# A change to a kernel

A Trainium2 kernel in raw Bass. Each change is traced through the code before it is run; then its result is given, and at the end why.

## The inputs

From the reference program:

~~~python
kernel_name = 'mk_xattn_ffn_d2_seqx_r8_0dfbd4'
~~~

The reference program's inputs, by name, type and shape:

~~~text
x: float32 [4, 256, 256]
ctx_2048: float32 [4, 256, 256]
L0_ffn_router_w: float32 [32, 256]
L0_ffn_router_b: float32 [32]
L0_ffn_gate_w: float32 [32, 192, 256]
L0_ffn_up_w: float32 [32, 192, 256]
L0_ffn_down_w: float32 [32, 256, 192]
L0_ffn_shared_gate_w: float32 [192, 256]
L0_ffn_shared_up_w: float32 [192, 256]
L0_ffn_shared_down_w: float32 [256, 192]
L1_xattn_gamma: float32 []
L1_ffn_gate_w: float32 [8, 256]
L1_ffn_w1: float32 [8, 176, 256]
L1_ffn_w2: float32 [8, 176, 256]
L1_ffn_w3: float32 [8, 256, 176]
L1_ffn_sw1: float32 [352, 256]
L1_ffn_sw2: float32 [352, 256]
L1_ffn_sw3: float32 [256, 352]
~~~

## The kernel

This version passes the check below. Parts that the changes do not touch are left out, as marked.

~~~python
from contextlib import ExitStack
import numpy as np
import concourse.bass as bass
from concourse import mybir
ALU = mybir.AluOpType
ACT = mybir.ActivationFunctionType
AX = mybir.AxisListType
F32 = mybir.dt.float32
F16 = mybir.dt.float16
BF16 = mybir.dt.bfloat16
I32 = mybir.dt.int32
U32 = mybir.dt.uint32
P = 128
LN_EPS = 1e-5
FP8_MAX = 448.0
ACT_EPS = 1e-4
W_EPS = 1e-6
ROUTED_SCALE = 1.8
BUFS = 4
EARLY = 9
HEAD = 32
class Moe:
    def __init__(self, name, E, K, half, shared, n_tok, unroll):
        self.name, self.E, self.K, self.J, self.S = name, E, K, half, shared
        most = (n_tok * K + (P - 1) * E) // P
        self.unroll = unroll
        self.tiles = -(-most // unroll) * unroll
        self.gu = 2 * 2 * 2 * half
def mk_xattn_ffn(nc, x, ctx, ctxT, router_w0, router_b0, w_gu0, w_dn0, gamma, router_w1, w_gu1, w_dn1, out):
    NT, _, H = x.shape
    C = H // P
    n_tok = NT * P
    NB = ctx.shape[0]
    HPT = P // HEAD
    nheads = NT * HPT
    SCALE = float(HEAD) ** -0.5
    L0 = Moe("m0", router_w0.shape[2], 4, w_dn0.shape[0], 1, n_tok, 16)
    L1 = Moe("m1", router_w1.shape[2], 2, w_dn1.shape[0], 2, n_tok, 8)
    for L in (L0, L1):
        L.stride = L.gu + 2 * H
    with ExitStack() as es:
        def sb(name, shape, dt=F32):
            return es.enter_context(nc.sbuf_tensor(name, shape, dt))
        def sem(name):
            return es.enter_context(nc.semaphore(name))
        bank = [es.enter_context(nc.psum_tensor(f"bank{i}", [P, 512], F32)) for i in range(8)]
        W_COLS = (L0.S + L0.E) * L0.stride
# ... lines 48 to 86 left out
        def routed(name, shape_of, dt=F32, rows=P):
            flat = sb(name, [rows, max(int(np.prod(shape_of(L))) for L in (L0, L1))], dt)
            for L in (L0, L1):
                shape = shape_of(L)
                v = flat[:, 0:int(np.prod(shape))]
                small[L.name][name] = v.rearrange("p (t k) -> p t k", t=shape[0]) if len(shape) == 2 else v
        routed("lg", lambda L: (NT, L.E))
        routed("m16", lambda L: (NT, L.E), BF16)
# ... lines 95 to 102 left out
        for n in ("cnt", "ntc", "endc"):
            routed(n, lambda L: (1,))
        routed("ntr", lambda L: (P,), BF16)
        routed("cmp", lambda L: (L.tiles,), BF16)
        routed("startb", lambda L: (L.E,))
        routed("tab", lambda L: (L.tiles,), U32)
        routed("te", lambda L: (L.tiles,), rows=1)
        routed("etab", lambda L: (L.tiles,), I32, rows=1)
        nm = sb("att_nm", [P, 4, 2])
        def part(at, cols):
            return arena[:, at:at + cols], at + cols
        LATE = 4
        late0 = (W_COLS // L0.stride - LATE) * L0.stride
        at = late0
        v_c, at = part(at, NB * C * H)
        c_c, at = part(at, NB * C * H)
        wq, at = part(at, NB * C * H // 2)
        assert at <= W_COLS
        wq = wq.bitcast(BF16).rearrange("p (b k n) -> p b k n", b=NB, k=C)
        v_x = xn[:].rearrange("p t h -> p (t h)")
        qx = ysb[:].rearrange("p s h -> p (s h)").bitcast(BF16)
        xqT = xg[:].rearrange("p s h -> p (s h)").bitcast(BF16).rearrange("p (t k m) -> p t k m", t=NT, k=C)
        L1_SCRATCH_AT, BACK_AT = 24000, 30000
        RS = {}
        for L, at in ((L0, late0), (L1, L1_SCRATCH_AT)):
            d = {}
            n = NT * L.K * L.E
            d["oh"], at0 = part(at, n)
            d["pr"], at0 = part(at0, n)
            d["base"], at0 = part(at0, NT * L.E)
            d["pos1"], at = part(at, NT * L.K * P // 2)
            d["til1"], at = part(at, NT * L.K * L.tiles // 2)
            at = max(at, at0)
            last = -(-(W_COLS - at) // L0.stride)
            d["xT"], at = part(at, NT * H)
            d["last"] = last
            d["xT"] = d["xT"].rearrange("p (t c m) -> p t c m", t=NT, c=C)
            d["oh"] = d["oh"].rearrange("p (t k e) -> p t k e", t=NT, k=L.K)
            d["pr"] = d["pr"].rearrange("p (t k e) -> p t k e", t=NT, k=L.K)
            d["base"] = d["base"].rearrange("p (t e) -> p t e", t=NT)
            d["pos1"] = d["pos1"].bitcast(F16).rearrange("p (a m) -> p a m", m=P)
            d["til1"] = d["til1"].bitcast(F16).rearrange("p (a m) -> p a m", m=L.tiles)
            assert at <= W_COLS
            RS[L.name] = d
        at = 0
        _, at = part(at, (L1.S + L1.E) * L1.stride)
        vT, at = part(at, NB * C * H)
        vT = vT.rearrange("p (b k n) -> p b k n", b=NB, k=C)
        k_sb, at = part(at, NT * H)
        k_sb = k_sb.rearrange("p (t n) -> p t n", t=NT)
        pr_sb, at = part(at, 4 * 2 * H)
        pT_sb, at = part(at, 2 * HPT * 2 * H)
        pr_sb = pr_sb.rearrange("p (b q k) -> p b q k", b=4, q=2)
        pT_sb = pT_sb.rearrange("p (b k q) -> p b k q", b=2 * HPT, k=2)
        inv_sb, at = part(at, H)
        att_sb, at = part(at, H)
        assert at <= L1_SCRATCH_AT
        c_x, at1 = part((L0.S + 2 * EARLY) * L0.stride, NT * H)
        assert at1 <= (L0.S + 3 * EARLY) * L0.stride
        back_rows = {}
        at = BACK_AT
        for L in (L0, L1):
            r, _ = part(at, NT * L.K * H)
            back_rows[L.name] = r.rearrange("p (t k h) -> p t k h", t=NT, k=L.K)
            assert at + NT * L.K * H <= W_COLS
        xn_d = {L.name: nc.dram_tensor(L.name + "_xn", (n_tok, H), F32, kind="Internal").ap() for L in (L0, L1)}
        ys_d = {L.name: nc.dram_tensor(L.name + "_ys", (L.tiles * P, H), F32, kind="Internal").ap() for L in (L0, L1)}
        batch_in = [sem(f"batch_in{b}") for b in range(NB)]
        ctxT_in = sem("ctxT_in")
        kv_in = [sem(f"kv_in{b}") for b in range(NB)]
        q_ready = sem("q_ready")
        small_in = sem("small_in")
        w_shared, w_early, w_late, w1_in = sem("w_shared"), sem("w_early"), sem("w_late"), sem("w1_in")
        consts = sem("consts")
        dve_step = sem("dve_step")
        pool_step = sem("pool_step")
        amc_ready, amcT_done, diag_ready, amb_done = (sem(n) for n in ("amc_ready", "amcT_done", "diag_ready", "amb_done"))
        c_mag, wq_ready, xq_ready, xqT_done, xqT_sb, xp_done, x1_ready = (
            sem(n) for n in ("c_mag", "wq_ready", "xq_ready", "xqT_done", "xqT_sb", "xp_done", "x1_ready"))
        rows_back = [sem(f"rows_back{t}") for t in range(NT)]
        rows_in = {L0.name: 16 * L0.K, L1.name: 16 * (L0.K + L1.K)}
        M = {}
        for L in (L0, L1):
            m = {n: sem(f"{L.name}_{n}") for n in (
                "xn_ready xn_stored rt_T rt_Tsb logits exp_in exp_out mask counts ntiles starts "
                "cmp owner table_e onehots tokens table idx_col idx_seen t_done xT_copied g_done "
                "sg_ready h_ready ht_done hT_copied d_done y_copied ").split()}
            m["xg_in"] = [sem(f"{L.name}_xg_in{i}") for i in range(BUFS)]
            m["y_stored"] = [sem(f"{L.name}_y_stored{i}") for i in range(BUFS)]
            m["early"] = {n: sem(f"{L.name}_early_{n}") for n in
                          "g_done evacuated h_ready ht_done hT_copied d_done y_copied added".split()}
            m["after"] = {n: sem(f"{L.name}_after_{n}") for n in
                          "g_done evacuated h_ready ht_done hT_copied d_done added".split()}
            M[L.name] = m
        x2_ready, s_done, nm_ready, p_raw, p_ready, tp_done, pT_ready, av_done, x3_ready = (
            sem(n) for n in ("x2_ready", "s_done", "nm_ready", "p_raw", "p_ready", "tp_done", "pT_ready", "av_done", "x3_ready"))
        inv_ready, att_ready = sem("inv_ready"), sem("att_ready")
        stats_ready, rstd_ready = sem("stats_ready"), sem("rstd_ready")
        out_ready, stored = sem("out_ready"), sem("stored")
        block = es.enter_context(nc.Block())
        def turns(eng, L, turn):
            n = L.tiles // L.unroll
            turn(0, 0, True, False)
            with eng.Fori(1, n - 1) as g:
                turn(g * L.unroll, g, False, False)
            turn((n - 1) * L.unroll, n - 1, False, True)
        every = {L.name: [(i, t) for i in range(L.S) for t in range(NT)] for L in (L0, L1)}
        n_early = {"m0": 5, "m1": 2}
        n_mid = {"m0": 3, "m1": 3}
        early_work = {n: every[n][:n_early[n]] for n in every}
        after_work = {n: every[n][n_early[n]:] for n in every}
        def inverse_deviation(engine, link, tiles, scale):
            a, b = tiles[0], tiles[-1] + 1
            h, r, w = ve[:, a:b], rstd[:, a:b], nt[:, a:b]
            link(engine.tensor_scalar(h, mv[:, a:b, 1], LN_EPS, -0.5 / scale ** 2, ALU.add, ALU.mult))
            link(engine.tensor_scalar(r.bitcast(I32), h.bitcast(I32), -0.5, float(0x5F3759DF - 2 ** 30 - 2 ** 22),
                                      ALU.mult, ALU.add))
            for _ in range(3):
                link(engine.tensor_tensor(w, h, r, ALU.mult))
                link(engine.tensor_tensor(w, w, r, ALU.mult))
                if engine is nc.vector:
                    link(engine.scalar_tensor_tensor(out=r, in0=w, scalar=1.5, in1=r, op0=ALU.add, op1=ALU.mult))
                else:
                    link(engine.tensor_scalar(w, w, 1.5, None, ALU.add))
                    link(engine.tensor_tensor(r, w, r, ALU.mult))
        by_pool = {5: ((4, 5), SCALE), 12: ((0, 1), 1.0), 14: ((6, 7), SCALE), 20: ((2, 3), 1.0), 28: ((4, 5), 1.0)}
        @block.sync
        def _(sp):
            for t in range(0, NT, 2):
                sp.dma_start(x_sb[:, t:t + 2, :], x[t:t + 2].rearrange("t p h -> p t h")).then_inc(batch_in[t // 2], 16)
            n0 = L0.S + L0.E
            def experts(L, a, b, w_gu, w_dn, done):
                w = arena[:, a * L.stride:b * L.stride].rearrange("p (e c) -> p e c", c=L.stride)
                sp.dma_start(w[:, :, 0:L.gu], w_gu[:, a:b, :]).then_inc(done, 16)
                sp.dma_start(w[0:L.J, :, L.gu:L.stride], w_dn[:, a:b, :]).then_inc(done, 16)
            def store_xn(L):
                m = M[L.name]
                sp.wait_ge(m["xn_ready"], NT)
                sp.dma_start(xn_d[L.name].rearrange("(t p) h -> p t h", p=P), xn[:]).then_inc(m["xn_stored"], 16)
            def store_tiles(L):
                m = M[L.name]
                def turn(base, group, first, last):
                    for j in range(L.unroll):
                        sp.wait_ge(m["y_copied"], base + j + 1)
                        b = j % BUFS
                        sp.dma_start(ys_d[L.name][bass.ds((base + j) * P, P), :], ysb[:, b, :]).then_inc(m["y_stored"][b], 16)
                turns(sp, L, turn)
                for b in range(BUFS):
                    sp.wait_ge(m["y_stored"][b], 16 * (L.tiles // BUFS))
            sp.wait_ge(ctxT_in, 16)
            experts(L0, 0, L0.S, w_gu0, w_dn0, w_shared)
            for i, a in enumerate(range(L0.S, n0 - LATE, EARLY)):
                if i == 2:
                    sp.wait_ge(xq_ready, 2)
                experts(L0, a, min(a + EARLY, n0 - LATE), w_gu0, w_dn0, w_early)
            store_xn(L0)
            last = RS["m0"]["last"]
            sp.wait_ge(M["m0"]["table"], 1)
            experts(L0, n0 - LATE, n0 - last, w_gu0, w_dn0, w_late)
            sp.wait_ge(M["m0"]["early"]["g_done"], n_early["m0"])
            sp.wait_ge(M["m0"]["after"]["g_done"], n_mid["m0"])
            experts(L0, n0 - last, n0, w_gu0, w_dn0, w_late)
            store_tiles(L0)
            sp.wait_ge(M["m0"]["d_done"], L0.tiles)
            for b in range(NB):
                sp.dma_start(k_sb[:, 2 * b:2 * b + 2, :], ctx[b].rearrange("(k p) n -> p k n", p=P)).then_inc(kv_in[b], 16)
                sp.dma_start(vT[:, b], ctxT[b].rearrange("(k p) n -> p k n", p=P)).then_inc(kv_in[b], 16)
            for t in range(NT):
                sp.wait_ge(rows_back[t], rows_in["m0"])
            cuts = [(L1.S + L1.E) * i // 3 for i in range(4)]
            for i in range(3):
                experts(L1, cuts[i], cuts[i + 1], w_gu1, w_dn1, w1_in)
            store_xn(L1)
            store_tiles(L1)
            for t in range(NT):
                sp.wait_ge(out_ready, t + 1)
                sp.dma_start(out[t], x_sb[:, t, :]).then_inc(stored, 16)
            sp.wait_ge(stored, 16 * NT)
        @block.gpsimd
        def _(pool):
            step = [0]
            def link(ins):
                step[0] += 1
                ins.then_inc(pool_step, 1)
                pool.wait_ge(pool_step, step[0])
            link(nc.gpsimd.memset(ident[:], 0.0))
            link(nc.gpsimd.memset(ident16[:], 0.0))
            link(nc.gpsimd.memset(ones16[:], 1.0))
            link(nc.gpsimd.memset(ones32[:], 1.0))
            for i in (ident, ident16):
                nc.gpsimd.affine_select(out=i[:], in_=i[:], compare_op=ALU.not_equal, fill=1.0, base=0,
                                        pattern=[[-1, P]], channel_multiplier=1).then_inc(consts, 1)
            nc.gpsimd.affine_select(out=tri16[:], in_=ones16[:], compare_op=ALU.is_gt, fill=0.0, base=0,
                                    pattern=[[1, P]], channel_multiplier=-1).then_inc(consts, 1)
            nc.gpsimd.affine_select(out=tri_in16[:], in_=ones16[:], compare_op=ALU.is_ge, fill=0.0, base=0,
                                    pattern=[[1, P]], channel_multiplier=-1).then_inc(consts, 1)
            for buf, pattern, rows in ((iota16, [[1, P]], 0), (iota_e, [[1, L0.E]], 0), (thr, [[P, NT]], 0),
                                       (tokid, [[P, NT]], 1)):
                nc.gpsimd.iota(buf[:], pattern, base=0, channel_multiplier=rows,
                               allow_small_or_imprecise_dtypes=True).then_inc(consts, 1)
            pool.wait_ge(c_mag, 1)
            link(nc.gpsimd.tensor_tensor(v_c, v_c, c_c, ALU.add))
            nc.gpsimd.tensor_tensor(wq.rearrange("p b k n -> p (b k n)"), v_c, c_c, ALU.subtract).then_inc(wq_ready, 1)
            def early_shared(L):
                q, work = M[L.name]["early"], early_work[L.name]
                for n in range(len(work) + 1):
                    if n < len(work):
                        pool.wait_ge(q["evacuated"], n + 1)
                        if n >= 2:
                            pool.wait_ge(q["ht_done"], n - 1)
                        nc.gpsimd.tensor_tensor(hh[:, n % 2, 0:2 * L.J], sg[:, n % 2, 0:2 * L.J], up[:, n % 2, 0:2 * L.J],
                                                ALU.mult).then_inc(q["h_ready"], 1)
                    if n >= 1:
                        t = work[n - 1][1]
                        pool.wait_ge(q["y_copied"], n)
                        nc.gpsimd.tensor_tensor(x_sb[:, t, :], x_sb[:, t, :], ysb[:, (n - 1) % 2, :],
                                                ALU.add).then_inc(q["added"], 1)
            def gathers(L):
                m, d = M[L.name], small[L.name]
                pool.wait_ge(m["xn_stored"], 16)
                pool.wait_ge(m["table"], 1)
                def turn(base, group, first, last):
                    for j in range(L.unroll):
                        s, b = base + j, j % BUFS
                        if not first or j >= BUFS:
                            pool.wait_ge(m["t_done"], s - BUFS + 1)
                        nc.gpsimd.tensor_copy(gidx[:, b:b + 1], d["tab"][:, bass.ds(s, 1)]).then_inc(m["idx_col"], 1)
                        pool.wait_ge(m["idx_col"], s + 1)
                        pool.sem_inc(m["idx_seen"], 1)
                        nc.gpsimd.indirect_dma_start(
                            out=xg[:, b, :], out_offset=None, in_=xn_d[L.name],
                            in_offset=bass.IndirectOffsetOnAxis(ap=gidx[:, b:b + 1], axis=0)).then_inc(m["xg_in"][b], 16)
                turns(pool, L, turn)
            def gather_back(L):
                m, d = M[L.name], small[L.name]
                for b in range(BUFS):
                    pool.wait_ge(m["y_stored"][b], 16 * (L.tiles // BUFS))
                for t in range(NT):
                    for k in range(L.K):
                        nc.gpsimd.indirect_dma_start(
                            out=back_rows[L.name][:, t, k, :], out_offset=None, in_=ys_d[L.name],
                            in_offset=bass.IndirectOffsetOnAxis(ap=d["back"][:, t, k:k + 1], axis=0)
                        ).then_inc(rows_back[t], 16)
            early_shared(L0)
            gathers(L0)
            gather_back(L0)
            for i, g in enumerate(sorted(by_pool)):
                pool.wait_ge(stats_ready, i + 1)
                inverse_deviation(nc.gpsimd, link, *by_pool[g])
                pool.sem_inc(rstd_ready, 1)
            early_shared(L1)
            gathers(L1)
            gather_back(L1)
        @block.scalar
        def _(act):
            act.dma_start(v_c.rearrange("p (b k n) -> p b k n", b=NB, k=C),
                          ctxT.rearrange("b (k p) n -> p b k n", p=P)).then_inc(ctxT_in, 16)
            act.dma_start(rw0[:], router_w0).then_inc(small_in, 16)
            act.dma_start(rb0[:], router_b0.to_broadcast([P, L0.E])).then_inc(small_in, 16)
            act.dma_start(rw1[:], router_w1).then_inc(small_in, 16)
            act.dma_start(gamma_sb[:], gamma.to_broadcast([P, 1])).then_inc(small_in, 16)
            for i in range(2):
                act.wait_ge(xqT_done, i + 1)
                nc.scalar.activation(xqT[:, 4 * i:4 * i + 4].rearrange("p t k m -> p (t k m)"),
                                     bank[i][:].bitcast(BF16), ACT.Copy).then_inc(xqT_sb, 1)
            def router_copies(L, pairs):
                m = M[L.name]
                for i in pairs:
                    act.wait_ge(m["rt_T"], i + 1)
                    nc.scalar.activation(RS[L.name]["xT"][:, 2 * i:2 * i + 2].rearrange("p t c m -> p (t c m)"),
                                         bank[i % 2][:], ACT.Copy).then_inc(m["rt_Tsb"], 1)
            def hT_out(L, q, n):
                act.wait_ge(q["ht_done"], n + 1)
                if n >= 2:
                    act.wait_ge(q["d_done"], n - 1)
                nc.scalar.activation(hT[0:L.J, n % 2].rearrange("p a m -> p (a m)"), bank[6][0:L.J, 0:2 * P],
                                     ACT.Copy).then_inc(q["hT_copied"], 1)
            def early_shared(L):
                q, J2, N = M[L.name]["early"], 2 * L.J, len(early_work[L.name])
                for n in range(N + 1):
                    if n >= 1:
                        hT_out(L, q, n - 1)
                    if n < N:
                        act.wait_ge(q["g_done"], n + 1)
                        if n >= 2:
                            act.wait_ge(q["h_ready"], n - 1)
                        nc.scalar.activation(sg[:, n % 2, 0:J2], bank[4 + n % 2][:, 0:J2], ACT.Silu)
                        nc.scalar.activation(up[:, n % 2, 0:J2], bank[4 + n % 2][:, J2:2 * J2],
                                             ACT.Copy).then_inc(q["evacuated"], 1)
                    if n >= 1:
                        act.wait_ge(q["d_done"], n)
                        if n >= 3:
                            act.wait_ge(q["added"], n - 2)
                        nc.scalar.activation(ysb[:, (n - 1) % 2, :], bank[7][:, 0:H], ACT.Copy).then_inc(q["y_copied"], 1)
            def after_shared(L, a, b):
                q, J2 = M[L.name]["after"], 2 * L.J
                for n in range(a, b + 1):
                    if n > a:
                        hT_out(L, q, n - 1)
                    if n < b:
                        act.wait_ge(q["g_done"], n + 1)
                        if n >= 2:
                            act.wait_ge(q["h_ready"], n - 1)
                        nc.scalar.activation(sg[:, n % 2, 0:J2], bank[4 + n % 2][:, 0:J2],
                                             ACT.Silu).then_inc(q["evacuated"], 1)
            def tiles(L):
                m = M[L.name]
                def xT_copy(s, j, early):
                    act.wait_ge(m["t_done"], s + 1)
                    if not early:
                        act.wait_ge(m["g_done"], s - 1)
                    nc.scalar.activation(xT[:, j % 2].rearrange("p c m -> p (c m)"), bank[j % 2][:, 0:H],
                                         ACT.Copy).then_inc(m["xT_copied"], 1)
                def turn(base, group, first, last):
                    if first:
                        xT_copy(0, 0, True)
                    for j in range(L.unroll):
                        s = base + j
                        if not (last and j == L.unroll - 1):
                            xT_copy(s + 1, j + 1, first and j + 1 < 2)
                        act.wait_ge(m["g_done"], s + 1)
                        if not first or j >= 2:
                            act.wait_ge(m["h_ready"], s - 1)
                        nc.scalar.activation(sg[:, j % 2, 0:2 * L.J], bank[2 + j % 2][:, 0:2 * L.J],
                                             ACT.Silu).then_inc(m["sg_ready"], 1)
                turns(act, L, turn)
            router_copies(L0, range(NT // 2))
            early_shared(L0)
            after_shared(L0, 0, n_mid["m0"])
            tiles(L0)
            act.wait_ge(M["m0"]["exp_in"], 1)
            nc.scalar.activation(small["m0"]["rw"][:], small["m0"]["rw"][:], ACT.Exp).then_inc(M["m0"]["exp_out"], 1)
            def softmax_exp(g):
                act.wait_ge(nm_ready, g + 1)
                if g >= 4:
                    act.wait_ge(tp_done, g - 3)
                for q in range(2):
                    nc.scalar.activation(pr_sb[:, g % 4, q, :], bank[g % 4][:, q * H:(q + 1) * H], ACT.Exp,
                                         bias=nm[:, g % 4, q:q + 1]).then_inc(p_raw, 1)
            def pT_copy(g):
                act.wait_ge(tp_done, g + 1)
                if g >= 2 * HPT:
                    act.wait_ge(av_done, g // HPT - 1)
                nc.scalar.activation(pT_sb[:, g % (2 * HPT)].rearrange("p k q -> p (k q)"), bank[4 + g % 2][:],
                                     ACT.Copy).then_inc(pT_ready, 1)
# ... lines 448 to 463 left out
        def _(dve):
            step = [0]
            def link(ins):
                step[0] += 1
                ins.then_inc(dve_step, 1)
                dve.wait_ge(dve_step, step[0])
            V = nc.vector
            def statistics(tiles, arrived=None):
                for t in tiles:
                    if arrived is not None and t % 2 == 0:
                        dve.wait_ge(arrived[t // 2], 16)
                    ins = V.bn_stats(st[:, t, :], x_sb[:, t, :])
                link(ins)
                for t in tiles:
                    ins = V.bn_aggr(mv[:, t, :], st[:, t, :])
                return ins
            def normalise(tiles, done=None):
                for t in tiles:
                    ins = V.tensor_scalar(xn[:, t, :], x_sb[:, t, :], mv[:, t, 0:1], rstd[:, t:t + 1],
                                          ALU.subtract, ALU.mult)
                    if done is not None:
                        ins.then_inc(done, 1)
                return ins
            def layernorm(tiles, done=None):
                link(statistics(tiles))
                inverse_deviation(V, link, tiles, 1.0)
                return normalise(tiles, done)
            def power_of_two(c, v):
                link(V.tensor_scalar(c.bitcast(I32), v.bitcast(I32), 0x7F800000, None, ALU.bitwise_and))
                return V.tensor_scalar(c, c, 2.0 ** -6, 1.5 * 2.0 ** 20, ALU.max, ALU.mult)
            link(statistics(range(NT // 2), batch_in))
            dve.wait_ge(ctxT_in, 16)
# ... lines 496 to 539 left out
            def routing(L):
                m, d, r = M[L.name], small[L.name], RS[L.name]
                E, K = L.E, L.K
                dve.wait_ge(m["logits"], NT)
                lg = bank[2][:, 0:NT * E].rearrange("p (t e) -> p t e", t=NT)
                if L is L0:
                    dve.wait_ge(small_in, 64)
                    link(V.tensor_tensor(d["lg"][:], lg, rb0[:].unsqueeze(1).broadcast_to([P, NT, E]), ALU.add))
                else:
                    link(V.tensor_copy(d["lg"][:], lg))
                if L is L1:
                    link(V.tensor_reduce(d["s1"][:], d["lg"][:], AX.X, ALU.max))
                    V.tensor_tensor(d["lg"][:], d["lg"][:], d["s1"][:].unsqueeze(2).broadcast_to([P, NT, E]),
# ... lines 553 to 567 left out
                with nc.allow_low_precision(reason="sums of at most one 1"):
                    V.tensor_reduce(d["m16"][:], r["oh"].rearrange("p t k e -> p t e k"), AX.X,
                                    ALU.add).then_inc(m["mask"], 1)
                if L is L0:
                    V.tensor_tensor(d["rw"][:], d["top"][:, :, 0:K], d["top"][:, :, 0:1].broadcast_to([P, NT, K]),
                                    ALU.subtract).then_inc(m["exp_in"], 1)
                else:
                    V.tensor_copy(d["rw"][:], d["top"][:, :, 0:K])
                dve.wait_ge(m["counts"], 1)
# ... lines 577 to 579 left out
                V.tensor_scalar(d["ntr"][0:E, :], ones16[0:E, :], d["ntc"][0:E, :], None, ALU.mult).then_inc(m["ntiles"], 1)
                dve.wait_ge(m["starts"], 1)
                link(V.tensor_copy(d["endc"][0:E, :], bank[3][0:E, 8:9]))
                V.tensor_scalar(d["cmp"][0:E, :], iota16[0:E, 0:L.tiles], d["endc"][0:E, :], None,
                                ALU.is_ge).then_inc(m["cmp"], 1)
                link(V.tensor_scalar(d["startb"][:], bank[3][:, 16:16 + E], float(P), None, ALU.mult))
                link(V.tensor_tensor(r["base"], bank[2][:, 0:NT * E].rearrange("p (t e) -> p t e", t=NT),
                                     d["startb"][:].unsqueeze(1).broadcast_to([P, NT, E]), ALU.add))
                link(V.tensor_tensor(r["pr"], r["oh"], r["base"].unsqueeze(2).broadcast_to([P, NT, K, E]), ALU.mult))
                link(V.tensor_reduce(d["slotf"][:], r["pr"], AX.X, ALU.add))
                V.tensor_copy(d["back"][:], d["slotf"][:])
                link(V.tensor_copy(d["sloti"][:], d["slotf"][:]))
                V.tensor_scalar(d["ti"][:], d["sloti"][:], 7, None, ALU.logical_shift_right)
                link(V.tensor_scalar(d["pi"][:], d["sloti"][:], P - 1, None, ALU.bitwise_and))
                V.tensor_copy(d["tf"][:], d["ti"][:])
                link(V.tensor_copy(d["pf"][:], d["pi"][:]))
                link(V.tensor_tensor(r["til1"], iota16[:, 0:L.tiles].unsqueeze(1).broadcast_to([P, NT * K, L.tiles]),
                                     d["tf"][:].rearrange("p t k -> p (t k)").unsqueeze(2).broadcast_to([P, NT * K, L.tiles]),
                                     ALU.is_equal))
                for t in range(NT):
                    w = r["til1"][:, t * K:(t + 1) * K, :]
                    V.tensor_scalar(w, w, tokid[:, t:t + 1], None, ALU.mult)
                    for k in range(K):
                        V.tensor_scalar(r["pos1"][:, t * K + k, :], iota16[:], d["pf"][:, t, k:k + 1], None,
                                        ALU.is_equal).then_inc(m["onehots"], 1)
                dve.wait_ge(m["owner"], 1)
                link(V.tensor_scalar(d["te"][:], bank[1][0:1, 0:L.tiles], float(E - 1), None, ALU.min))
                V.tensor_scalar(d["etab"][:], d["te"][:], float(L.S), float(L.stride), ALU.add,
                                ALU.mult).then_inc(m["table_e"], 1)
                dve.wait_ge(m["tokens"], 1)
                V.tensor_copy(d["tab"][:], bank[0][:, 0:L.tiles]).then_inc(m["table"], 1)
            def after_shared(L, a, b, last=False):
                q, J2, work = M[L.name]["after"], 2 * L.J, after_work[L.name]
                for n in range(a, b + 1):
                    if n < b:
                        dve.wait_ge(q["evacuated"], n + 1)
                        if n >= 2:
                            dve.wait_ge(q["ht_done"], n - 1)
                        V.tensor_tensor(hh[:, n % 2, 0:J2], sg[:, n % 2, 0:J2], bank[4 + n % 2][:, J2:2 * J2],
                                        ALU.mult).then_inc(q["h_ready"], 1)
                    if n > a:
                        t = work[n - 1][1]
                        dve.wait_ge(q["d_done"], n)
                        V.tensor_tensor(x_sb[:, t, :], x_sb[:, t, :], bank[7][:, 0:H], ALU.add).then_inc(q["added"], 1)
                        if last and work[n - 1][0] == L.S - 1:
                            dve.wait_ge(q["added"], n)
                            combine(L, t, out_ready)
            def tiles(L):
                m = M[L.name]
                J2 = 2 * L.J
                def ht_copy(s, j, early):
                    dve.wait_ge(m["ht_done"], s + 1)
                    if not early:
                        dve.wait_ge(m["d_done"], s - 1)
                    V.tensor_copy(hT[0:L.J, j % 2].rearrange("p a m -> p (a m)"),
                                  bank[4 + j % 2][0:L.J, 0:2 * P]).then_inc(m["hT_copied"], 1)
                def y_copy(s, j, first, group):
                    dve.wait_ge(m["d_done"], s + 1)
                    if not first or j >= BUFS:
                        dve.wait_ge(m["y_stored"][j % BUFS], 16 * (group * (L.unroll // BUFS) + j // BUFS))
                    V.tensor_copy(ysb[:, j % BUFS, :], bank[6 + j % 2][:, 0:H]).then_inc(m["y_copied"], 1)
                def turn(base, group, first, last):
                    for j in range(L.unroll):
                        s = base + j
                        if not (first and j == 0):
                            ht_copy(s - 1, j - 1, first and j - 1 < 2)
                        dve.wait_ge(m["sg_ready"], s + 1)
                        if not first or j >= 2:
                            dve.wait_ge(m["ht_done"], s - 1)
                        V.tensor_tensor(hh[:, j % 2, 0:J2], sg[:, j % 2, 0:J2], bank[2 + j % 2][:, J2:2 * J2],
                                        ALU.mult).then_inc(m["h_ready"], 1)
                        if not (first and j == 0):
                            y_copy(s - 1, j - 1, first, group)
                    if last:
                        ht_copy(base + L.unroll - 1, L.unroll - 1, False)
                        y_copy(base + L.unroll - 1, L.unroll - 1, False, group)
                turns(dve, L, turn)
            def combine(L, t, ready):
                m, d, rows = M[L.name], small[L.name], back_rows[L.name]
                dve.wait_ge(rows_back[t], rows_in[L.name])
                for k in range(L.K):
                    ins = V.scalar_tensor_tensor(out=x_sb[:, t, :], in0=rows[:, t, k, :], scalar=d["rw"][:, t, k:k + 1],
                                                 in1=x_sb[:, t, :], op0=ALU.mult, op1=ALU.add)
                    if k < L.K - 1:
                        link(ins)
                ins.then_inc(ready, 1)
            layernorm(range(NT), M["m0"]["xn_ready"])
            routing(L0)
            after_shared(L0, 0, n_mid["m0"])
            tiles(L0)
            d = small["m0"]
            dve.wait_ge(M["m0"]["exp_out"], 1)
            link(V.tensor_reduce(d["s2"][:], d["rw"][:], AX.X, ALU.add))
            link(V.reciprocal(d["s2"][:], d["s2"][:]))
            link(V.tensor_scalar(d["s2"][:], d["s2"][:], ROUTED_SCALE, None, ALU.mult))
            link(V.tensor_tensor(d["rw"][:], d["rw"][:], d["s2"][:].unsqueeze(2).broadcast_to([P, NT, L0.K]), ALU.mult))
            def head_max(g):
                dve.wait_ge(s_done, g + 1)
                if g >= 4:
                    dve.wait_ge(p_raw, 2 * g - 6)
                V.tensor_reduce(nm[:, g % 4, :], bank[g % 4][:].rearrange("p (q k) -> p q k", q=2),
                                AX.X, ALU.max, negate=True).then_inc(nm_ready, 1)
            def tile_out(t):
                dve.wait_ge(av_done, t + 1)
                V.reciprocal(inv_sb, bank[7][:, 0:H]).then_inc(inv_ready, 1)
                dve.wait_ge(inv_ready, t + 1)
                V.scalar_tensor_tensor(out=att_sb, in0=bank[6][:, 0:H], scalar=gamma_sb[:], in1=inv_sb,
                                       op0=ALU.mult, op1=ALU.mult).then_inc(att_ready, 1)
                dve.wait_ge(att_ready, t + 1)
                V.tensor_tensor(x_sb[:, t, :], x_sb[:, t, :], att_sb, ALU.add).then_inc(x3_ready, 1)
            def take(t):
                combine(L0, t, x2_ready)
                dve.wait_ge(x2_ready, t + 1)
            dve.wait_ge(small_in, 64)
            dve.wait_ge(M["m0"]["early"]["added"], n_early["m0"])
            dve.wait_ge(M["m0"]["after"]["added"], n_mid["m0"])
            def queries(tiles, deviations=False):
                if not deviations:
                    link(statistics(tiles))
                    inverse_deviation(V, link, tiles, SCALE)
                normalise(tiles, q_ready)
            take(0)
            queries([0])
            take(1)
            queries([1])
            take(2)
            take(3)
            between = {0: [lambda: queries([2, 3])]}
            for t in range(4, NT, 2):
                at = HPT * t - 11
                between.setdefault(at - 2, []).append(lambda t=t: take(t))
                between.setdefault(at, []).append(lambda t=t: take(t + 1))
            for g in range(4):
                head_max(g)
                for work in between.get(g, []):
                    work()
            for g in range(nheads):
                if g >= 4:
                    for work in between.get(g, []):
                        work()
                if g in by_pool:
                    statistics(by_pool[g][0]).then_inc(stats_ready, 1)
                if g - 3 in by_pool:
                    group_tiles, scale = by_pool[g - 3]
                    dve.wait_ge(rstd_ready, sum(k <= g - 3 for k in by_pool))
                    if scale == SCALE:
                        queries(group_tiles, True)
                    else:
                        normalise(group_tiles, M["m1"]["xn_ready"])
                if g + 4 < nheads:
                    head_max(g + 4)
                if g % HPT == 2 and g > HPT:
                    t = g // HPT - 1
                    tile_out(t)
                    dve.wait_ge(x3_ready, t + 1)
            tile_out(NT - 1)
            dve.wait_ge(x3_ready, NT)
            layernorm([NT - 2, NT - 1], M["m1"]["xn_ready"])
            routing(L1)
            after_shared(L1, 0, n_mid["m1"])
            tiles(L1)
# ... lines 741 to 743 left out
        def _(pe):
            T = nc.tensor
# ... lines 746 to 765 left out
            def shared_steps(L, part, a, b, start, end):
                q = M[L.name][part]
                work = (early_work if part == "early" else after_work)[L.name]
                J2 = 2 * L.J
                for n in range(start, end):
# ... lines 771 to 788 left out
                    if n > a:
                        pe.wait_ge(q["hT_copied"], n)
                        if n >= 2:
                            pe.wait_ge(q["y_copied" if part == "early" else "added"], n - 1)
                        elif part == "after":
                            pe.wait_ge(M[L.name]["early"]["y_copied"], n_early[L.name])
# ... lines 795 to 799 left out
            def turn_rows(L, i):
                m = M[L.name]
                pe.wait_ge(m["xn_ready"], 2 * i + 2)
                if i >= 2:
                    pe.wait_ge(m["rt_Tsb"], i - 1)
                for t in (2 * i, 2 * i + 1):
                    for c in range(C):
                        at = ((t % 2) * C + c) * P
                        ins = T.transpose(bank[i % 2][:, at:at + P], xn[:, t, c * P:(c + 1) * P], ident[:])
                ins.then_inc(m["rt_T"], 1)
            def routing(L, rw, w_in, turned=0):
                m, d, r = M[L.name], small[L.name], RS[L.name]
                E, K = L.E, L.K
# ... lines 813 to 823 left out
                N = n_early[L.name]
# ... lines 825 to 849 left out
                shared_steps(L, "after", 0, n_mid[L.name], 0, n_mid[L.name] + 1)
            def tiles(L):
# ... lines 852 to 855 left out
                def weights_of(s):
                    return pe.value_load(d["etab"][0:1, bass.ds(s, 1)], min_val=0, max_val=top)
                def turn_in(s, j, group, early):
                    pe.wait_ge(m["xg_in"][j % BUFS], 16 * (group * (L.unroll // BUFS) + j // BUFS + 1))
                    if not early:
                        pe.wait_ge(m["xT_copied"], s - 1)
                    for c in range(C):
                        ins = T.transpose(bank[j % 2][:, c * P:(c + 1) * P], xg[:, j % BUFS, c * P:(c + 1) * P], ident[:])
                    ins.then_inc(m["t_done"], 1)
                def gate_up(j, c, off):
                    return T.matmul(bank[2 + j % 2][:, 0:2 * J2], xT[:, j % 2, c, :],
                                    arena[:, bass.ds(off + c * 2 * J2, 2 * J2)], start=(c == 0), stop=(c == C - 1))
                def turn_h(s, j, early):
                    pe.wait_ge(m["h_ready"], s + 1)
                    if not early:
                        pe.wait_ge(m["hT_copied"], s - 1)
                    for a in range(2):
                        ins = T.transpose(bank[4 + j % 2][0:L.J, a * P:(a + 1) * P], hh[:, j % 2, a * L.J:(a + 1) * L.J],
                                          ident[:])
                    ins.then_inc(m["ht_done"], 1)
                def down(s, j, off, early):
                    pe.wait_ge(m["hT_copied"], s + 1)
                    if not early:
                        pe.wait_ge(m["y_copied"], s - 1)
                    for a in range(2):
                        ins = T.matmul(bank[6 + j % 2][:, 0:H], hT[0:L.J, j % 2, a, :],
                                       arena[0:L.J, bass.ds(off + L.gu + a * H, H)], start=(a == 0), stop=(a == 1))
                    ins.then_inc(m["d_done"], 1)
                def turn(base, group, first, last):
                    before = None if first else weights_of(base - 1)
                    off = weights_of(base)
                    for j in range(L.unroll):
# ... lines 888 to 892 left out
                        gate_up(j, 0, off)
                        if before is not None:
                            turn_h(s - 1, j - 1, first and j - 1 < 2)
                        if not (last and j == L.unroll - 1):
                            turn_in(s + 1, j + 1, group, first and j + 1 < 2)
                        gate_up(j, 1, off).then_inc(m["g_done"], 1)
                        after = weights_of(s + 1) if j + 1 < L.unroll else None
                        if before is not None:
                            down(s - 1, j - 1, before, first and j - 1 < 2)
                        before, off = off, after
                    if last:
                        turn_h(base + L.unroll - 1, L.unroll - 1, False)
                        down(base + L.unroll - 1, L.unroll - 1, before, False)
                turn_in(0, 0, 0, True)
                turns(pe, L, turn)
# ... lines 908 to 925 left out
            def turn_p(g):
                pe.wait_ge(p_raw, 2 * g + 2)
                if g >= 2:
                    pe.wait_ge(pT_ready, g - 1)
                for k in range(2):
                    for q in range(2):
                        ins = T.transpose(bank[4 + g % 2][:, (2 * k + q) * P:(2 * k + q + 1) * P],
                                          pr_sb[:, g % 4, q, k * P:(k + 1) * P], ident[:])
                ins.then_inc(tp_done, 1)
# ... lines 935 to 965 left out
            shared_steps(L1, "after", n_mid["m1"], len(after_work["m1"]), n_mid["m1"], len(after_work["m1"]) + 1)
def kernel(**inputs):
# ... lines 968 to 971 left out
    def chunks(w):
        n, h = w.shape
        return np.ascontiguousarray(w.T.reshape(h // P, P, n).transpose(1, 0, 2))
    def experts(gate, up, down):
        e, i, h = gate.shape
        gu = np.concatenate([gate, up], axis=1).transpose(2, 0, 1).reshape(h // P, P, e, 2 * i).transpose(1, 2, 0, 3)
        dn = down.transpose(2, 0, 1).reshape(2, i // 2, e, h).transpose(1, 2, 0, 3)
        return np.ascontiguousarray(gu.reshape(P, e, -1)), np.ascontiguousarray(dn.reshape(i // 2, e, -1))
    def halves(w, i, axis):
        return np.stack(np.split(w, w.shape[axis] // i, axis=axis))
    i0 = a["L0_ffn_gate_w"].shape[1]
    gu0, dn0 = experts(*(np.concatenate([halves(a["L0_ffn_shared_" + n], i0, ax), a["L0_ffn_" + n]])
# ... lines 984 to 988 left out
    H = x.shape[2]
# ... lines 990 to 997 left out
    args = [nc.dram_tensor(n, v.shape, mybir.dt.from_np(v.dtype), kind="ExternalInput").ap() for n, v in arrays.items()]
    out = nc.dram_tensor("out", arrays["x"].shape, F32, kind="ExternalOutput").ap()
    mk_xattn_ffn(nc, *args, out)
    r = run_bass_kernel_spmd(nc, [arrays], core_ids=[0])
    return r.results[0]["out"].reshape(x.shape)
~~~

## The check

Each version is built for the chip and then run in the instruction-level simulator with its race detector on. The run must end, and the outputs must be finite and agree with the reference within bounds. A version can fail by a data race, a semaphore race, a deadlock, NaN or inf, wrong values, a read of memory that it has not written, or a refusal by the build. The simulator fills memory that was never written with NaN and refuses most reads of bytes that still belong to an earlier tile. The race detector takes semaphore waits and drains, with what follows from them, as order. Queue order serves between TensorE's matmuls and transposes, except in the row-tile case below; on another engine it does not order a compute instruction's write after an earlier compute instruction's read, whatever the distance. It also counts as data races, when nothing orders them, two engines on one PSUM bank and 32-partition quadrant, reads included; two matmuls from different row tiles of one tiling mode into one bank and quadrant; and two Pool instructions in which different Q7 cores both read or both write the same 16 partitions, the cores being counted from each operand's start partition. A wait on an engine's compute instruction covers its earlier compute instructions. Most reads of SBUF or PSUM bytes last written under another tensor's name are refused, padding included.

## Change 1, to the kernel above

~~~diff
--- before.py
+++ after.py
@@ -337,8 +337,12 @@
                 m, d = M[L.name], small[L.name]
                 for b in range(BUFS):
                     pool.wait_ge(m["y_stored"][b], 16 * (L.tiles // BUFS))
+                before = rows_in[L.name] - 16 * L.K
                 for t in range(NT):
                     for k in range(L.K):
+                        if t * L.K + k >= 2:
+                            t2, k2 = divmod(t * L.K + k - 2, L.K)
+                            pool.wait_ge(rows_back[t2], before + 16 * (k2 + 1))
                         nc.gpsimd.indirect_dma_start(
                             out=back_rows[L.name][:, t, k, :], out_offset=None, in_=ys_d[L.name],
                             in_offset=bass.IndirectOffsetOnAxis(ap=d["back"][:, t, k:k + 1], axis=0)
~~~

### Trace

1. The diff has one hunk, in the Pool function `gather_back`. It adds `before = rows_in[L.name] - 16 * L.K`. It also adds, ahead of each gather from the third on, `pool.wait_ge(rows_back[t2], before + 16 * (k2 + 1))`, where `t2, k2 = divmod(t * L.K + k - 2, L.K)`. It touches only the semaphores `rows_back[t]`. No buffer, bank, shape or DMA operand changes.

2. Constants. `rows_in` is 16·4 = 64 for m0 and 16·(4+2) = 96 for m1. So `before` is 64 − 64 = 0 for L0 and 96 − 32 = 64 for L1. By the time L1 runs, L0 has added exactly 64 to each `rows_back[t]`, so the base is right. The name `before` is local to `gather_back`; the `before` in the PE's `turn` is a different one.

3. Can an added wait be unreachable? L0, n=2 (t=0, k=2): t2=0, k2=0, wait `rows_back[0] >= 16`. n=3: k2=1, wait for 32. n=4 (t=1, k=0): k2=2, wait for 48. n=5: k2=3, wait for 64. n=6: t2=1, k2=0, wait `rows_back[1] >= 16`. With NT=8 (implied by `by_pool` and the last pair NT−2, NT−1), the last trip is n=31: t2=7, k2=1, wait for 32. Each threshold is covered by gathers already issued, since gather n−2 precedes the wait in the Pool's own stream. Those gathers depend only on the `y_stored` waits above. Deadlock is closed by `.then_inc(rows_back[t], 16)` on the earlier gathers.

4. L1, K=2. n=2 (t=1, k=0): t2=0, k2=0, wait `rows_back[0] >= 80`. n=3: k2=1, wait for 96. n=15, the last: t2=6, k2=1, wait `rows_back[6] >= 96`. All are reachable. Could L0 increments still be outstanding here? `sp.wait_ge(rows_back[t], rows_in["m0"])` on every t precedes the loads of L1 weights and the L1 stores, and `gather_back(L1)` waits for those stores through `y_stored`. No stale L0 increment mixes in.

5. Is each wait met by one definite set of increments? At L0, n=2, the Pool has issued gather 0 (t=0, k=0) and gather 1 (t=0, k=1). Both carry `.then_inc(rows_back[t], 16)` on `rows_back[0]`. Nothing sits between them, because the guard is `if t * L.K + k >= 2`. The wait is for 16 out of a possible 32. Either gather completing first meets it, and so does a mix of per-engine increments from both.

6. Does being on one Pool queue give an order that resolves step 5? The Trainium skill's DMA page says otherwise: each transfer's increments come from up to 16 engines finishing independently, and with two DMAs in flight on one semaphore the intermediate threshold can pass before the earlier one has landed. It asks for one semaphore per in-flight slot. So the wait for 16 does not identify gather 0.

7. Does the next wait repeat this? At n=3, gathers 0, 1 and 2 all add to `rows_back[0]`, a possible 48, and the wait is for 32. Any two of the three can supply it. At n=4 the possible total is 64 (gathers 0 to 3) and the wait is for 48, again ambiguous. At n=5 the wait is for 64, the full total of t=0, and gather 4 adds to `rows_back[1]`; that one is unambiguous. In L1, n=2 waits for 80 with k=0 and k=1 both in flight toward 96, so it is ambiguous too.

8. Contrast with the other waits on this semaphore. `combine` waits for `rows_in[L.name]` and the sync engine for `rows_in["m0"]`. Both need every increment issued until then, so any completion order gives the same meaning. `xg_in[b]` and `y_stored[b]` are split by buffer. The intermediate thresholds on `rows_back` are of another kind.

9. Data consequences. Gathers write disjoint slices `back_rows[L.name][:, t, k, :]` and read `ys_d`, complete after `y_stored`. Nothing consumes data on the strength of the new waits; the consumer still waits for the full count. So no new data race, stale read or value change follows, only added throttling on the Pool. The waits also delay the Pool's later `by_pool` work. The sync engine's waits and `combine` depend only on the gathers, so no cycle forms.

10. Weighing. Data, values, bounds and progress all hold. The fault is the partial-count wait at L0, t=0, k=2: `rows_back[0] >= 16` with two unordered DMAs both adding 16. It exists on every schedule, since both gathers are issued with no wait between them. The forecast is that the race detector reports a wait that different increments can meet. The remaining doubt is whether it treats gathers of one Pool queue as ordered in completion.

Verdict before the run: it fails with a semaphore race (chance of passing: 13 in 100).

### Result

The version failed with a semaphore race.

~~~text
SemaphoreRace: Pool (I-921) waits for semaphore $129 rows_back0 >= 16, which can be met by Pool (I-915) (incremented it to 16) and also by Pool (I-918) (incremented it to 32): on hardware the wait may pass after either.
~~~

## Trying a fix

Step 5 found this fault: the Pool wait `rows_back0 >= 16` (I-921) is the one before gather 2 of m0. I-915 and I-918 match gathers 0 and 1, both unordered on that semaphore, raising it to 16 and 32. Adjacent gathers need separate semaphores, which also mends step 7's cases.

~~~diff
--- before.py
+++ after.py
@@ -180,6 +180,9 @@
         c_mag, wq_ready, xq_ready, xqT_done, xqT_sb, xp_done, x1_ready = (
             sem(n) for n in ("c_mag", "wq_ready", "xq_ready", "xqT_done", "xqT_sb", "xp_done", "x1_ready"))
-        rows_back = [sem(f"rows_back{t}") for t in range(NT)]
-        rows_in = {L0.name: 16 * L0.K, L1.name: 16 * (L0.K + L1.K)}
+        rows_back = [sem(f"rows_back{i}") for i in range(2)]
+        rows_in = {L0.name: 0, L1.name: 8 * NT * L0.K}
+        def wait_rows(eng, L, t):
+            for lane in rows_back:
+                eng.wait_ge(lane, rows_in[L.name] + 8 * L.K * (t + 1))
         M = {}
         for L in (L0, L1):
@@ -268,6 +271,5 @@
                 sp.dma_start(k_sb[:, 2 * b:2 * b + 2, :], ctx[b].rearrange("(k p) n -> p k n", p=P)).then_inc(kv_in[b], 16)
                 sp.dma_start(vT[:, b], ctxT[b].rearrange("(k p) n -> p k n", p=P)).then_inc(kv_in[b], 16)
-            for t in range(NT):
-                sp.wait_ge(rows_back[t], rows_in["m0"])
+            wait_rows(sp, L0, NT - 1)
             cuts = [(L1.S + L1.E) * i // 3 for i in range(4)]
             for i in range(3):
@@ -338,14 +340,14 @@
                 for b in range(BUFS):
                     pool.wait_ge(m["y_stored"][b], 16 * (L.tiles // BUFS))
-                before = rows_in[L.name] - 16 * L.K
+                before = rows_in[L.name]
                 for t in range(NT):
                     for k in range(L.K):
-                        if t * L.K + k >= 2:
-                            t2, k2 = divmod(t * L.K + k - 2, L.K)
-                            pool.wait_ge(rows_back[t2], before + 16 * (k2 + 1))
+                        n = t * L.K + k
+                        if n >= 2:
+                            pool.wait_ge(rows_back[n % 2], before + 16 * (n // 2))
                         nc.gpsimd.indirect_dma_start(
                             out=back_rows[L.name][:, t, k, :], out_offset=None, in_=ys_d[L.name],
                             in_offset=bass.IndirectOffsetOnAxis(ap=d["back"][:, t, k:k + 1], axis=0)
-                        ).then_inc(rows_back[t], 16)
+                        ).then_inc(rows_back[n % 2], 16)
             early_shared(L0)
             gathers(L0)
@@ -661,5 +663,5 @@
             def combine(L, t, ready):
                 m, d, rows = M[L.name], small[L.name], back_rows[L.name]
-                dve.wait_ge(rows_back[t], rows_in[L.name])
+                wait_rows(dve, L, t)
                 for k in range(L.K):
                     ins = V.scalar_tensor_tensor(out=x_sb[:, t, :], in0=rows[:, t, k, :], scalar=d["rw"][:, t, k:k + 1],
~~~

Gather n now follows a wait for every earlier increment on its own semaphore, so each threshold names one set and two gathers may still be in flight. Consumers wait on both: 32 per tile in m0, then 256 plus 16 per tile in m1. Later increments are ordered after the counted ones. The patch frees six semaphores. The remaining risks are a left-out use of `rows_back` and the order between the layers, which the sync engine's full wait should supply. Chance of passing: 88 in 100.

The patched version passed the check.

The run confirms the patched version as a whole, which was not run on a chip. The patch cures the fault and keeps the limit of two gathers in flight. It gives up the semaphore per tile, but adds no order for `combine`: the throttle already makes the gathers of earlier tiles land before those of tile t are complete. The hunks were not tested one by one.

## Why change 1 failed

The deciding rule is the one in the Trainium skill's DMA page: transfers finish engine by engine, so with two in flight on one semaphore an intermediate value does not say which landed. The original kernel shared each semaphore among K gathers safely, because its waiters asked only for the full 64 or 96.

On a chip the wait could indeed pass early. The printed code shows no damage from that: gathers write disjoint slices, `combine` still waits for the full count, and the original had no throttle at all. Only the intended limit of two in flight would be lost (not run).

The trace in hindsight. The forecast was right. Step 5 decided it, and step 6 supplied the completion rule. NT=8 in step 3 was inferred, but the failing pair does not depend on it. The result settles step 10's doubt: gathers issued from one Pool queue are not taken as ordered in completion. The message did not reach the ambiguous waits of step 7; the patched version has none of them, since each of its two semaphores has one gather in flight at a time.

To carry over. When a change adds a throttle that waits for part of the count on a DMA semaphore, list every DMA already issued that increments it; if more than one may be in flight, a count short of the total of all those issued identifies none of the ones in flight, even from one issuing queue.
